# A change to a kernel

A Trainium2 kernel in Tile for eight cores. Each change is traced through the code before it is run; then its result is given, and at the end why.

## The reference

~~~python
import numpy as np
import jax
import jax.numpy as jnp
def _softmax(x, axis=-1):
    return jax.nn.softmax(x, axis=axis)
def _gelu(x):
    return jax.nn.gelu(x, approximate=True)
def _silu(x):
    return jax.nn.silu(x)
def _sigmoid(x):
    return jax.nn.sigmoid(x)
def _layernorm(x, axis=-1, eps=1e-05):
    m = jnp.mean(x, axis=axis, keepdims=True)
    v = jnp.var(x, axis=axis, keepdims=True)
    return (x - m) / jnp.sqrt(v + eps)
def _scatter_add(tgt, idx, src, axis=0):
    return tgt.at[idx].add(src)
def _segment_sum(src, seg, n):
    return jax.ops.segment_sum(src, seg, n)
kernel_name = 'mk_prb_d1_jaxref_r4_9d6eb3'
def setup_float32(seed: int=0):
    np.random.seed(seed)
    _w = jnp.asarray
    def _L0_attn_setup():
        import jax, jax.numpy as jnp
        import numpy as np
        N_HEAD = 16
        MA_K = 0.02
        LEAKY_SLOPE = 0.02
        NEG_INF = -1000000000.0
        def _heads(t, H):
            B, T, C = t.shape
            return t.reshape(B, T, H, C // H).transpose(0, 2, 1, 3)
        key = jax.random.key(0)
        k1, k2, k3, k4 = jax.random.split(key, 4)
        B, T, C = (2, 512, 256)
        x = jax.random.normal(k1, (B, T, C), dtype=jnp.float32)
        s = 1.0 / np.sqrt(C)
        W_attn = jax.random.normal(k2, (C, 2 * C), dtype=jnp.float32) * s
        W_k2 = jax.random.normal(k3, (C, C), dtype=jnp.float32) * s
        W_proj = jax.random.normal(k4, (C, C), dtype=jnp.float32) * s
        return {'x': x, 'W_attn': W_attn, 'W_k2': W_k2, 'W_proj': W_proj}
    _L0_attn_in = _L0_attn_setup()
    def _L0_ffn_setup():
        import jax, jax.numpy as jnp
        import numpy as np
        DIM = 256
        def _reference_tuple_inner(x, W_r, W_k, W_v, mu_r, mu_k):
            B, T, C = x.shape
            x_prev = jnp.concatenate([jnp.zeros((B, 1, C), x.dtype), x[:, :-1, :]], axis=1)
            xr = mu_r * x + (1.0 - mu_r) * x_prev
            xk = mu_k * x + (1.0 - mu_k) * x_prev
            r = jax.nn.sigmoid(jnp.einsum('btc,dc->btd', xr, W_r))
            k = jnp.einsum('btc,dc->btd', xk, W_k)
            k_act = jnp.square(jax.nn.relu(k))
            out = r * jnp.einsum('btc,dc->btd', k_act, W_v)
            new_state = x[:, -1, :]
            return (out, new_state)
        key = jax.random.key(0)
        ks = jax.random.split(key, 6)
        B, T, C = (8, 512, DIM)
        x = jax.random.normal(ks[0], (B, T, C), dtype=jnp.float32)
        s = 1.0 / np.sqrt(C)
        W_r = jax.random.uniform(ks[1], (C, C), jnp.float32, -s, s)
        W_k = jax.random.uniform(ks[2], (C, C), jnp.float32, -s, s)
        W_v = jax.random.uniform(ks[3], (C, C), jnp.float32, -s, s)
        mu_r = jax.random.uniform(ks[4], (C,), jnp.float32)
        mu_k = jax.random.uniform(ks[5], (C,), jnp.float32)
        return {'x': x, 'W_r': W_r, 'W_k': W_k, 'W_v': W_v, 'mu_r': mu_r, 'mu_k': mu_k}
    _L0_ffn_in = _L0_ffn_setup()
    _d = {'L0_attn_x': _L0_attn_in['x'], 'L0_attn_W_attn': _L0_attn_in['W_attn'], 'L0_attn_W_k2': _L0_attn_in['W_k2'], 'L0_attn_W_proj': _L0_attn_in['W_proj'], 'L0_ffn_W_r': _L0_ffn_in['W_r'], 'L0_ffn_W_k': _L0_ffn_in['W_k'], 'L0_ffn_W_v': _L0_ffn_in['W_v'], 'L0_ffn_mu_r': _L0_ffn_in['mu_r'], 'L0_ffn_mu_k': _L0_ffn_in['mu_k']}
    _x0 = _d['L0_attn_x']
    _d['L0_attn_x'] = jax.random.normal(jax.random.fold_in(jax.random.key(0), 1), (4, 2048, 256), dtype=_x0.dtype)
    del _x0
    return _d
def reference_float32(L0_attn_x, L0_attn_W_attn, L0_attn_W_k2, L0_attn_W_proj, L0_ffn_W_r, L0_ffn_W_k, L0_ffn_W_v, L0_ffn_mu_r, L0_ffn_mu_k):
    def _L0_attn_ref(x, W_attn, W_k2, W_proj):
        import jax, jax.numpy as jnp
        import numpy as np
        N_HEAD = 16
        MA_K = 0.02
        LEAKY_SLOPE = 0.02
        NEG_INF = -1000000000.0
        def _heads(t, H):
            B, T, C = t.shape
            return t.reshape(B, T, H, C // H).transpose(0, 2, 1, 3)
        B, T, C = x.shape
        H = N_HEAD
        d = C // H
        scale = 1.0 / jnp.sqrt(jnp.asarray(d, x.dtype))
        qk = x @ W_attn
        q, k = jnp.split(qk, 2, axis=-1)
        q = _heads(q, H)
        k = _heads(k, H)
        v = _heads(x, H)
        scores = jnp.einsum('bhtd,bhsd->bhts', q, k) * scale
        causal = jnp.tril(jnp.ones((T, T), dtype=bool))
        scores = jnp.where(causal, scores, NEG_INF)
        attn = jax.nn.softmax(scores, axis=-1)
        y = jnp.einsum('bhts,bhsd->bhtd', attn, v)
        e = v[:, :, 1:, :] - y[:, :, :-1, :]
        k2 = _heads(x[:, :-1, :] @ W_k2, H)
        q2 = q[:, :, 1:, :]
        qa = -jax.nn.leaky_relu(-q2 * scale, negative_slope=LEAKY_SLOPE)
        ka = jax.nn.sigmoid(MA_K * (k2 * scale))
        w = jnp.einsum('bhtd,bhsd->bhts', qa, ka)
        w = jnp.tril(w)
        y2 = jnp.einsum('bhts,bhsd->bhtd', w, e)
        y2 = jnp.concatenate([jnp.zeros_like(y2[:, :, :1, :]), y2], axis=2)
        def merge(t):
            return t.transpose(0, 2, 1, 3).reshape(B, T, C)
        return merge(y) @ W_proj + merge(y2) @ W_proj
    def _L0_ffn_ref(x, W_r, W_k, W_v, mu_r, mu_k):
        import jax, jax.numpy as jnp
        import numpy as np
        DIM = 256
        def _reference_tuple_inner(x, W_r, W_k, W_v, mu_r, mu_k):
            B, T, C = x.shape
            x_prev = jnp.concatenate([jnp.zeros((B, 1, C), x.dtype), x[:, :-1, :]], axis=1)
            xr = mu_r * x + (1.0 - mu_r) * x_prev
            xk = mu_k * x + (1.0 - mu_k) * x_prev
            r = jax.nn.sigmoid(jnp.einsum('btc,dc->btd', xr, W_r))
            k = jnp.einsum('btc,dc->btd', xk, W_k)
            k_act = jnp.square(jax.nn.relu(k))
            out = r * jnp.einsum('btc,dc->btd', k_act, W_v)
            new_state = x[:, -1, :]
            return (out, new_state)
        return _reference_tuple_inner(x, W_r, W_k, W_v, mu_r, mu_k)[0]
    x = L0_attn_x
    xn = _layernorm(x, axis=-1)
    x = x + _L0_attn_ref(xn, L0_attn_W_attn, L0_attn_W_k2, L0_attn_W_proj) + _L0_ffn_ref(xn, L0_ffn_W_r, L0_ffn_W_k, L0_ffn_W_v, L0_ffn_mu_r, L0_ffn_mu_k)
    return x
_drawn_inputs = setup_float32
def setup_float32(seed=0):
    import zlib
    import numpy as np
    out = dict(_drawn_inputs(seed))
    spreads = {}
    factors = {'L0_attn_W_k2': 64.0,
     'L0_ffn_W_r': 8.0,
     'L0_ffn_W_k': 8.0,
     'L0_ffn_W_v': 8.0,
     'L0_ffn_mu_r': 8.0,
     'L0_ffn_mu_k': 8.0,
     'L0_attn_W_attn': 8.0,
     'L0_attn_W_proj': 6.532}
    for name, (base, spread) in spreads.items():
        noise = np.random.default_rng([zlib.crc32(name.encode()), seed]).standard_normal(out[name].shape)
        drawn = base * np.exp(spread * noise) if base else spread * noise
        out[name] = jnp.asarray(drawn.astype(out[name].dtype))
    for name, factor in factors.items():
        out[name] = (out[name] * factor).astype(out[name].dtype)
    return out
def setup_inputs():
    return {k: jnp.asarray(v).astype(jnp.bfloat16) for k, v in setup_float32(0).items()}
def reference(**inputs):
    out = reference_float32(**{k: v.astype(jnp.float32) for k, v in inputs.items()})
    return jax.tree.map(lambda v: v.astype(jnp.bfloat16), out)
~~~

## The kernel

This version passes the check below.

~~~python
import collections
import contextlib
import ml_dtypes
import numpy as np
from concourse import mybir
import concourse.bass as bass
from concourse.kernels.custom_comms.mesh import tile_mesh_allgather_device, tile_mesh_alltoall_device
AF = mybir.ActivationFunctionType
ALU = mybir.AluOpType
AX = mybir.AxisListType
BF = mybir.dt.bfloat16
F32 = mybir.dt.float32
RG = [list(range(8))]
NEG = -1.0e30
class Ring:
    def __init__(self, n=3):
        self.n, self.i, self.free, self.pend = n, 0, [0.0] * n, []
    def take(self):
        s = self.i % self.n
        self.i += 1
        self.pend.append(s)
        return s
    def at(self, d=0):
        return self.free[(self.i + d) % self.n]
    def done(self, t):
        for s in self.pend:
            self.free[s] = t
        self.pend = []
class Lane:
    def __init__(self):
        self.q = collections.deque()
        self.ready = 0.0
def input_shard_spec():
    return {}
def kernel(tc, ins, outs):
    nc = tc.nc
    x = ins["L0_attn_x"]
    Wa, Wk2, Wp = ins["L0_attn_W_attn"], ins["L0_attn_W_k2"], ins["L0_attn_W_proj"]
    Wr, Wk, Wv = ins["L0_ffn_W_r"], ins["L0_ffn_W_k"], ins["L0_ffn_W_v"]
    mur, muk = ins["L0_ffn_mu_r"], ins["L0_ffn_mu_k"]
    out = outs[0]
    pid = nc.partition_id()
    b = pid // 2
    hf = pid % 2
    edge = np.ones((8, 16), np.float32)
    edge[0, 0:4] = 0.0
    edge_t = nc.inline_tensor(edge)
    bf = ml_dtypes.bfloat16
    r = np.arange(128)
    ident_t = nc.inline_tensor(np.eye(128, dtype=np.float32).astype(bf))
    pos = 64 * np.arange(2)[None, :, None] + (r % 64)[:, None, None]
    mlo_n = np.where(r[None, None, :] > pos, NEG, 0.0)
    mhi_n = np.where(r[None, None, :] < pos, NEG, 0.0)
    i64_n = ((r % 64)[:, None] == np.arange(64)[None, :]).astype(np.float32)
    mask_t = nc.inline_tensor(np.concatenate([mlo_n.reshape(128, 256), mhi_n.reshape(128, 256), i64_n], axis=1).astype(np.float32).astype(bf))
    kb_n = (r % 32 == 16).astype(np.float32)[:, None]
    sm_n = np.broadcast_to((r // 32)[:, None, None, None] == np.arange(4)[None, None, :, None], (128, 2, 4, 16)).reshape(128, 128)
    cf_t = nc.inline_tensor(np.concatenate([kb_n, sm_n.astype(np.float32)], axis=1).astype(np.float32))
    es = contextlib.ExitStack()
    with es:
        cst = es.enter_context(tc.sbuf_pool(name="cst", bufs=1))
        wk = es.enter_context(tc.sbuf_pool(name="wk", bufs=2))
        ptp = es.enter_context(tc.sbuf_pool(name="ptp", bufs=5))
        ps_m = es.enter_context(tc.psum_pool(name="ps_m", bufs=2))
        ps_e = es.enter_context(tc.psum_pool(name="ps_e", bufs=3))
        ps_v = es.enter_context(tc.psum_pool(name="ps_v", bufs=1))
        ring = Ring()
        def misc(shape, dt=F32):
            ring.take()
            return ps_e.tile(shape, dt, name="pe")
        xall = cst.tile([128, 4, 4, 256], BF, name="xall")
        xa = [xall[:, k] for k in range(4)]
        xv = [cst.tile([128, 4, 128], BF, name=f"xv{k}") for k in range(4)]
        wq_s = cst.tile([128, 2, 128], BF, name="wq_s")
        wk_s = cst.tile([128, 2, 128], BF, name="wk_s")
        wk2_s = cst.tile([128, 2, 128], BF, name="wk2_s")
        wp = cst.tile([128, 2, 256], BF, name="wp")
        def ld_x(k, eng):
            src = x[bass.ds(b, 1), 512 * k:512 * (k + 1), :].rearrange("o (i p) c -> p (o i) c", p=128)
            eng.dma_start(out=xa[k], in_=src)
        ident = cst.tile([128, 128], BF, name="ident")
        msk = cst.tile([128, 576], BF, name="msk")
        cf = cst.tile([128, 129], F32, name="cf")
        ld_x(0, nc.sync)
        nc.sync.dma_start(out=ident[:], in_=ident_t[:, :])
        nc.sync.dma_start(out=cf[:], in_=cf_t[:, :])
        nc.scalar.dma_start(out=wk_s[:], in_=Wa[:, bass.ds(hf * 128 + 256, 128)].rearrange("(c p) n -> p c n", p=128))
        nc.scalar.dma_start(out=wq_s[:], in_=Wa[:, bass.ds(hf * 128, 128)].rearrange("(c p) n -> p c n", p=128))
        nc.scalar.dma_start(out=msk[:], in_=mask_t[:, :])
        nc.scalar.dma_start(out=wk2_s[:], in_=Wk2[:, bass.ds(hf * 128, 128)].rearrange("(c p) n -> p c n", p=128))
        for k in range(4):
            if k:
                ld_x(k, nc.sync)
            src = x[bass.ds(b, 1), 512 * k:512 * (k + 1), bass.ds(hf * 128, 128)].rearrange("o (i p) c -> p (o i) c", p=128)
            nc.sync.dma_start(out=xv[k][:], in_=src)
        nc.sync.dma_start(out=wp[:], in_=Wp[:, :].rearrange("(c p) n -> p c n", p=128))
        wf_s = {}
        for nm, W in (("r", Wr), ("k", Wk), ("v", Wv)):
            t = cst.tile([128, 2, 256], BF, name=f"wf_s{nm}")
            nc.sync.dma_start(out=t[:], in_=W[:, :].rearrange("(c p) n -> p c n", p=128))
            wf_s[nm] = t
        mu_s = cst.tile([128, 2, 2], BF, name="mu_s")
        with nc.allow_non_contiguous_dma(reason="small"):
            nc.sync.dma_start(out=mu_s[:, 0, :], in_=mur[:].rearrange("(c p) -> p c", p=128))
            nc.sync.dma_start(out=mu_s[:, 1, :], in_=muk[:].rearrange("(c p) -> p c", p=128))
        xo = cst.tile([128, 4, 2, 256], BF, name="xo")
        for bb in range(4):
            src = x[bb, :, :].rearrange("(k t) d -> t k d", t=512)[bass.ds(pid * 64, 64), :, :]
            nc.sync.dma_start(out=xo[64 * (bb % 2):64 * (bb % 2) + 64, :, bb // 2, :], in_=src)
        xp = cst.tile([16, 256], BF, name="xp")
        nc.sync.dma_start(out=xp[0:4, :], in_=x[:, bass.ds((pid * 64 + 2047) % 2048, 1), :].rearrange("b o d -> (b o) d"))
        for k in range(1, 4):
            nc.sync.dma_start(out=xp[4 * k:4 * k + 4, :], in_=x[:, bass.ds(pid * 64 + (512 * k - 1), 1), :].rearrange("b o d -> (b o) d"))
        edge_s = cst.tile([16, 1], F32, name="edge_s")
        with nc.allow_non_contiguous_dma(reason="small"):
            nc.sync.dma_start(out=edge_s[:], in_=edge_t[bass.ds(pid, 1), :].rearrange("o p -> p o"))
        i64 = msk[:, 512:576]
        def mlo(x, q):
            return msk[64 * x:64 * x + 64, 128 * q:128 * q + 128]
        def mhi(x, q):
            return msk[64 * x:64 * x + 64, 256 + 128 * q:384 + 128 * q]
        kbias = cf[:, 0:1]
        smask = cf[:, 1:129]
        pads = {}
        for name in ("wkp", "wqp", "wk2p"):
            pads[name] = cst.tile([128, 2, 8, 32], BF, name=name)
            nc.vector.memset(pads[name][:], 0.0)
        wqp, wkp, wk2p = pads["wqp"], pads["wkp"], pads["wk2p"]
        def padw(dst, src):
            nc.vector.tensor_copy(dst[:, :, :, 0:16], src[:].rearrange("p c (h d) -> p c h d", d=16))
        mpad = cst.tile([128, 2, 4, 256], BF, name="mpad")
        nc.vector.memset(mpad[:], 0.0)
        phalf = cst.tile([128, 16], F32, name="phalf")
        nc.vector.memset(phalf[:], -0.5)
        vaug = [cst.tile([128, 4 * 8 * 17 + 32 - 17], BF, name=f"vaug{k}") for k in range(4)]
        for k in range(4):
            nc.gpsimd.memset(vaug[k][:, 16:544:17], 1.0)
            nc.gpsimd.memset(vaug[k][:, 544:], 0.0)
        vsh = cst.tile([128, 16, 128], BF, name="vsh")
        nc.gpsimd.memset(vsh[:, 15, :], 0.0)
        sbd = cst.tile([128, 4, 128], BF, name="sbd")
        qbd = [cst.tile([128, 4, 512], BF, name=f"qbd{G}") for G in range(2)]
        qbm = [cst.tile([128, 2, 512], BF, name=f"qbm{G}") for G in range(2)]
        for t in qbm:
            nc.vector.memset(t[:], 0.0)
        wqz = cst.tile([128, 2, 2, 8, 32], BF, name="wqz")
        ebt = [cst.tile([128, 128], BF, name=f"eb{i}") for i in range(2)]
        def late_memsets():
            for G in range(2):
                nc.gpsimd.memset(qbd[G][:], 0.0)
        def stats(src, n, parts, name):
            st = wk.tile([parts, n, 6], F32, name=name + "st")
            mv = cst.tile([parts, n, 2], F32, name=name + "mv")
            rs = cst.tile([parts, n], F32, name=name + "rs")
            def part(lo, hi):
                for i in range(lo, hi):
                    nc.vector.bn_stats(st[:, i, :], src[:, i, :])
                for i in range(lo, hi):
                    nc.vector.bn_aggr(mv[:, i, :], st[:, i, :])
            def fin():
                nc.vector.tensor_scalar(rs[:], mv[:, :, 1], 1e-5, None, op0=ALU.add)
                nc.gpsimd.tensor_tensor(rs[:], rs[:], phalf[0:parts, 0:n], op=ALU.pow)
            return mv, rs, part, fin
        xnT = [cst.tile([128, 2, 512], BF, name=f"xnT{k}") for k in range(4)]
        qT = [[cst.tile([128, 512], BF, name=f"qT{G}_{k}") for k in range(4)] for G in range(2)]
        qa = [[cst.tile([128, 512], BF, name=f"qa{G}_{k}") for k in range(4)] for G in range(2)]
        kT = [[cst.tile([128, 512], BF, name=f"kT{G}_{k}") for k in range(4)] for G in range(2)]
        kaT = [[cst.tile([128, 512], BF, name=f"kaT{G}_{k}") for k in range(4)] for G in range(2)]
        kat = [cst.tile([128, 4, 256], BF, name=f"kat{k}") for k in range(4)]
        vc = cst.tile([128, 16, 128], BF, name="vc")
        def prologue(k):
            mv, rs, part, fin = stats(xa[k], 4, 128, f"ln{k}")
            for i in (0, 2):
                part(i, i + 2)
                if k:
                    yield 0, 0, 850, 0
            fin()
            if k:
                yield 0, 0, 100, 1500
            if k == 0:
                padw(wkp, wk_s)
                padw(wqp, wq_s)
            xn = wk.tile([128, 4, 256], BF, name="xn")
            for i in range(4):
                nc.vector.tensor_scalar(xn[:, i, :], xa[k][:, i, :], mv[:, i, 0:1], rs[:, i:i + 1], op0=ALU.subtract, op1=ALU.mult)
                if k and i % 2 == 1:
                    yield 0, 0, 520, 0
            for i in range(4):
                nc.gpsimd.tensor_scalar(vc[:, 4 * k + i, :], xv[k][:, i, :], mv[:, i, 0:1], rs[:, i:i + 1], op0=ALU.subtract, op1=ALU.mult)
            nc.gpsimd.tensor_copy(vaug[k][:, 0:544].rearrange("p (i h d) -> p i h d", i=4, h=8)[:, :, :, 0:16], vc[:, 4 * k:4 * k + 4, :].rearrange("p i (h d) -> p i h d", d=16))
            yield
            for c in range(2):
                tp = misc([128, 512], BF)
                for i in range(4):
                    nc.tensor.transpose(tp[:, 128 * i:128 * i + 128], xn[:, i, 128 * c:128 * c + 128], ident[:])
                if k == 0 and c == 0:
                    nc.vector.tensor_copy(xnT[k][:, c, :], tp[:])
                else:
                    nc.scalar.copy(xnT[k][:, c, :], tp[:])
                yield
            def proj(w, G):
                pq = misc([128, 512], F32)
                for c in range(2):
                    nc.tensor.matmul(pq[:], w[:, c, 4 * G:4 * G + 4, :].rearrange("p h d -> p (h d)"), xnT[k][:, c, :], start=(c == 0), stop=(c == 1))
                return pq
            for G in range(2):
                pk = proj(wkp, G)
                nc.scalar.activation(kT[G][k][:], pk[:], AF.Identity, bias=kbias)
                yield
                pq = proj(wqp, G)
                if k == 0:
                    nc.vector.tensor_copy(qT[G][k][:], pq[:])
                else:
                    nc.scalar.copy(qT[G][k][:], pq[:])
                nc.scalar.activation(qa[G][k][:], pq[:], AF.Relu, scale=-0.245)
                ql = wk.tile([128, 512], BF, name="ql")
                nc.gpsimd.tensor_scalar(ql[:], qT[G][k][:], -0.005, 0.0, op0=ALU.mult, op1=ALU.add)
                nc.gpsimd.tensor_tensor(qa[G][k][:], qa[G][k][:], ql[:], op=ALU.add)
                yield
        def prologue2(k):
            for G in range(2):
                pk = misc([128, 512], F32)
                for c in range(2):
                    nc.tensor.matmul(pk[:], wk2p[:, c, 4 * G:4 * G + 4, :].rearrange("p h d -> p (h d)"), xnT[k][:, c, :], start=(c == 0), stop=(c == 1))
                nc.scalar.activation(kaT[G][k][:], pk[:], AF.Tanh, scale=0.0025)
                nc.gpsimd.tensor_scalar(kaT[G][k][:], kaT[G][k][:], 0.5, 0.5, op0=ALU.mult, op1=ALU.add)
                yield
            for i2 in range(2):
                pk = misc([128, 2, 256], F32)
                for ii in range(2):
                    i = 2 * i2 + ii
                    for c in range(2):
                        nc.tensor.matmul(pk[:, ii, :], xnT[k][:, c, 128 * i:128 * i + 128], wk2p[:, c, :, :].rearrange("p h d -> p (h d)"), start=(c == 0), stop=(c == 1))
                nc.scalar.activation(kat[k][:, 2 * i2:2 * i2 + 2, :], pk[:], AF.Tanh, scale=0.0025)
                nc.gpsimd.tensor_scalar(kat[k][:, 2 * i2:2 * i2 + 2, :], kat[k][:, 2 * i2:2 * i2 + 2, :], 0.5, 0.5, op0=ALU.mult, op1=ALU.add)
                yield
        ysb = [cst.tile([128, 4, 128], BF, name=f"ysb{k}") for k in range(4)]
        qbmd = set()
        def fill_qbm(k, G):
            if (k, G) in qbmd:
                return
            qbmd.add((k, G))
            eng = nc.vector if k == 0 else nc.gpsimd
            for g in range(4):
                eng.tensor_copy(qbm[G][32 * g:32 * g + 32, g % 2, :], qT[G][k][32 * g:32 * g + 32, :])
        def mdst(base):
            ap = bass.AP(tensor=base.tensor, offset=base.offset + 16, ap=[list(base.ap[0]), [64, 2], [160, 2]])
            return ap
        def max_items(a, n, G):
            items = []
            for i in range(a, a + n):
                k, ii = i // 4, i % 4
                L = 128 * (i + 1)
                nch = (L + 511) // 512
                mpt = wk.tile([128, 4, 4], F32, name="mpt", bufs=4)
                for c in range(nch):
                    w = min(512, L - 512 * c)
                    hs = [(0, 1, 2, 3)] if w <= 256 else [(0, 2), (1, 3)]
                    for gs in hs:
                        last = c == nch - 1
                        def pe(k=k, ii=ii, c=c, w=w, gs=gs, last=last):
                            pm = ps_m.tile([128, len(gs), 1024 // len(gs)], F32, name="pm")
                            half = len(gs) // 2
                            order = [(x * half + y, gs[x * half + y]) for y in range(half) for x in range(2)]
                            for n2, g in order:
                                rs = slice(64 * (g // 2), 64 * (g // 2) + 64)
                                nc.tensor.matmul(pm[:, n2, 0:w], qbm[G][rs, g % 2, 128 * ii:128 * ii + 128], kT[G][c][rs, 0:w], start=(n2 % half == 0), stop=True, skip_group_check=True)
                            if last:
                                for q in range(2):
                                    for n2, g in order:
                                        o = w - 128 + 64 * q
                                        nc.tensor.matmul(pm[:, n2, o:o + 64], mhi(g // 2, q), i64[64 * (g // 2):64 * (g // 2) + 64, :], start=False, stop=True, skip_group_check=True)
                            return pm
                        def dve(pm, i=i, c=c, w=w, gs=gs, mpt=mpt, nch=nch, last=last):
                            nc.vector.tensor_reduce(mpt[:, gs[0]:gs[-1] + 1:gs[1] - gs[0], c], pm[:, :, 0:w], axis=AX.X, op=ALU.max)
                            if last and gs[-1] == 3:
                                base = mpad[:, G, i % 4, :]
                                nc.vector.tensor_reduce(mdst(base), mpt[:, :, 0:nch].rearrange("p (x z) c -> p x z c", z=2), axis=AX.X, op=ALU.max, negate=True)
                        items.append((gs, pe, dve, 85 + 1.042 * w * len(gs), (len(gs) // 2) * (w + 128 * last)))
            return items
        def qaug(a, n, G):
            k, o = a // 4, 128 * (a % 4)
            qg = wk.tile([128, 2, 512], BF, name="qg", bufs=3)
            for z in range(2):
                pq = misc([128, 128 * n], F32)
                for c in range(2):
                    nc.tensor.matmul(pq[:], wqz[:, c, z, 4 * G:4 * G + 4, :].rearrange("p h d -> p (h d)"), xnT[k][:, c, o:o + 128 * n], start=(c == 0), stop=True, skip_group_check=c > 0)
                for ii in range(n):
                    nc.tensor.matmul(pq[:, 128 * ii:128 * ii + 128], mpad[:, G, (a + ii) % 4, 128 * z:128 * z + 128], ident[:], start=False, stop=True, skip_group_check=True)
                nc.scalar.copy(qg[:, z, 0:128 * n], pq[:])
            return qg
        pvb = ps_v.tile([128, 4, 4, 32], F32, name="pv")
        npv = [0]
        class ExpUnit:
            def __init__(self, a, n, G):
                self.a, self.n, self.G = a, n, G
                self.pv = None
                self.qg = None
                self.first = True
                segs = [(j, 0, n) for j in range(a)] + [(a + d, d, n - d) for d in range(n)]
                if n == 4:
                    segs[-2], segs[-1] = segs[-1], segs[-2]
                self.items = []
                cur, w = [], 0
                for (j, d, m) in segs:
                    if w + m > 4:
                        self.items.append(cur)
                        cur, w = [], 0
                    cur.append((j, d, m, w))
                    w += m
                self.items.append(cur)
                self.todo = [(st, gp) for st in range(len(self.items)) for gp in range(2)]
                self.left = len(self.todo)
                self.pts = {}
            def width(self, st):
                return 128 * sum(m for _, _, m, _ in self.items[st])
            def pick(self, gp):
                st = self.todo[0][0]
                for it in self.todo[0:2]:
                    if it[0] == st and it[1] != gp:
                        self.todo.remove(it)
                        return it
                return self.todo.pop(0)
            def kw(self, j, g):
                return kT[self.G][j // 4][64 * (g // 2):64 * (g // 2) + 64, 128 * (j % 4):128 * (j % 4) + 128]
            def pe(self, st, gp, inter):
                gs = (gp, gp + 2)
                out = []
                for g in gs:
                    ring.take()
                    out.append(ps_e.tile([128, 512], F32, name="pe"))
                mms = [(p, g, n, x) for p, g in zip(out, gs) for n, x in enumerate(self.items[st])]
                if inter:
                    mms.sort(key=lambda y: y[2])
                for p, g, n, (j, d, m, w) in mms:
                    q = self.qg[64 * (g // 2):64 * (g // 2) + 64, g % 2, :]
                    nc.tensor.matmul(p[:, 128 * w:128 * (w + m)], self.kw(j, g), q[:, 128 * d:128 * (d + m)], start=(n == 0), stop=True, skip_group_check=n > 0)
                for (j, d, m, w) in self.items[st]:
                    if j >= self.a:
                        for q in range(2):
                            for p, g in zip(out, gs):
                                o = 128 * w + 64 * q
                                nc.tensor.matmul(p[:, o:o + 64], mlo(g // 2, q), i64[64 * (g // 2):64 * (g // 2) + 64, :], start=False, stop=True, skip_group_check=True)
                return out
            def act(self, st, gp, ps):
                if st not in self.pts:
                    self.pts[st] = ptp.tile([128, 4, 512], BF, name="pt")
                w = self.width(st)
                for g2 in range(2):
                    nc.scalar.activation(self.pts[st][:, gp + 2 * g2, 0:w], ps[g2][:, 0:w], AF.Exp, scale=0.25)
            def pvmm(self, st, gp):
                a, n, G, pt = self.a, self.n, self.G, self.pts[st]
                if self.pv is None:
                    if n == 4 or npv[0] + n > 4:
                        npv[0] = 0
                    self.pv = pvb[:, npv[0]:npv[0] + n]
                    npv[0] += n
                for g in (gp, gp + 2):
                    for (j, d, m, w) in self.items[st]:
                        for ii in range(d, d + m):
                            o = 128 * (w + ii - d)
                            c = 17 * (8 * (j % 4) + 4 * G + g)
                            nc.tensor.matmul(self.pv[:, ii, g, :], pt[:, g, o:o + 128], vaug[j // 4][:, c:c + 32], start=self.first, stop=True, skip_group_check=True)
                            self.first = False
                self.left -= 1
                if self.left == 0:
                    k, o = a // 4, a % 4
                    rl = wk.tile([128, 4, 4, 1], F32, name="rl")
                    nc.vector.reciprocal(rl[:, 0:n], self.pv[:, :, :, 16:17])
                    nc.vector.tensor_tensor(ysb[k][:, o:o + n, 64 * G:64 * G + 64].rearrange("p i (g d) -> p i g d", d=16), self.pv[:, :, :, 0:16], rl[:, 0:n].to_broadcast([128, n, 4, 16]), op=ALU.mult)
                    return True
                return False
        sacc = [cst.tile([128, 128], F32, name=f"sacc{i}") for i in range(2)]
        zT = [cst.tile([128, 512], BF, name=f"zT{k}") for k in range(4)]
        ztok = [cst.tile([128, 4, 128], BF, name=f"ztok{z}") for z in range(2)]
        linw = {}
        def fill_qbd(k):
            for G in range(2):
                for g in range(4):
                    nc.gpsimd.tensor_copy(qbd[G][32 * g:32 * g + 32, g, :], qa[G][k][32 * g:32 * g + 32, :])
        def lin_w():
            while "v" not in done:
                yield 0, 0, 0, 1000
            for i in range(16):
                k, ii = i // 4, i % 4
                while ("p2", k) not in done or i > nz[0] + 2:
                    yield 0, 0, 0, 500
                if ii == 0:
                    fill_qbd(k)
                    yield 0, 0, 0, 4500
                wts = []
                for G in range(2):
                    pw = misc([128, 4, 128], F32)
                    nc.tensor.matmul(pw[:], kaT[G][k][:, 128 * ii:128 * ii + 128], qbd[G][:, :, 128 * ii:128 * ii + 128], start=True, stop=True)
                    wt = wk.tile([128, 4, 128], BF, name="wt", bufs=6)
                    nc.scalar.copy(wt[:], pw[:])
                    nc.gpsimd.affine_select(out=wt[:], in_=wt[:], compare_op=ALU.is_ge, fill=0.0, base=-1, pattern=[[0, 4], [1, 128]], channel_multiplier=-1)
                    wts.append(wt)
                    if G == 1:
                        linw[i] = wts
                    yield 260, 478, 0, 0
        nz = [0]
        def lin(i):
            k, ii = i // 4, i % 4
            while i not in linw:
                yield 0, 0, 0, 300
            eb = ebt[i % 2]
            nc.gpsimd.tensor_tensor(eb[:], ysb[k][:, ii, :], vsh[:, i, :], op=ALU.subtract)
            yield 0, 0, 0, 600
            if i < 15:
                pst = misc([128, 2, 64], F32)
                for G in range(2):
                    nc.tensor.matmul(pst[:, G, :], kat[k][:, ii, 128 * G:128 * G + 128], eb[:, 64 * G:64 * G + 64], start=(G == 0), stop=True, skip_group_check=True)
                sa = sacc[i % 2]
                if i == 0:
                    nc.scalar.copy(sa[:], pst[:].rearrange("p g d -> p (g d)"))
                else:
                    sd = wk.tile([128, 128], F32, name="sd")
                    nc.scalar.copy(sd[:], pst[:].rearrange("p g d -> p (g d)"))
                    nc.gpsimd.tensor_tensor(sa[:], sd[:], sacc[(i - 1) % 2][:], op=ALU.add)
                nc.gpsimd.tensor_tensor(sbd[:, i % 4, :], sa[:], smask, op=ALU.mult)
                yield 120, 160, 0, 0
            lin_z(i)
            nz[0] = i + 1
            yield 450, 160, 0, 500
            if i % 4 == 3:
                tp = misc([128, 512], BF)
                for i2 in range(4):
                    nc.tensor.transpose(tp[:, 128 * i2:128 * i2 + 128], ztok[k % 2][:, i2, :], ident[:])
                nc.scalar.copy(zT[k][:], tp[:])
                fin = Lane()
                fin.q.append(task(finish(k), ("fin", k)))
                lanes.insert(0, fin)
                yield 300, 478, 0, 0
        def lin_z(i):
            k, ii = i // 4, i % 4
            eb, wts = ebt[i % 2], linw[i]
            pz = misc([128, 128], F32)
            nc.tensor.matmul(pz[:], ident[:], ysb[k][:, ii, :], start=True, stop=True)
            if i > 0:
                for G in range(2):
                    nc.tensor.matmul(pz[:, 64 * G:64 * G + 64], qa[G][k][:, 128 * ii:128 * ii + 128], sbd[:, (i - 1) % 4, 64 * G:64 * G + 64], start=False, stop=True, skip_group_check=True)
            for h in range(8):
                nc.tensor.matmul(pz[:, 16 * h:16 * h + 16], wts[h // 4][:, h % 4, :], eb[:, 16 * h:16 * h + 16], start=False, stop=True, skip_group_check=True)
            nc.scalar.copy(ztok[k % 2][:, ii, :], pz[:])
        R = cst.tile([128, 8, 256], F32, name="R")
        def ffn():
            mu_f = cst.tile([128, 2, 2], F32, name="mu_f")
            mu1 = cst.tile([128, 2, 2], F32, name="mu1")
            nc.vector.tensor_copy(mu_f[:], mu_s[:])
            nc.vector.tensor_scalar(mu1[:], mu_f[:], -1.0, 1.0, op0=ALU.mult, op1=ALU.add)
            wT = {}
            for nm in ("r", "k", "v"):
                tp = misc([128, 2, 256], BF)
                for c in range(2):
                    for dd in range(2):
                        nc.tensor.transpose(tp[:, c, 128 * dd:128 * dd + 128], wf_s[nm][:, dd, 128 * c:128 * c + 128], ident[:])
                if nm == "v":
                    t = cst.tile([128, 2, 256], BF, name="wvT")
                    nc.scalar.mul(t[:], tp[:], 0.5)
                    wT["v"] = t
                else:
                    z = 0 if nm == "r" else 1
                    a = cst.tile([128, 2, 2, 256], BF, name=f"w{nm}T")
                    for c in range(2):
                        nc.scalar.activation(a[:, 0, c, :], tp[:, c, :], AF.Copy, scale=mu_f[:, z, c:c + 1])
                        nc.scalar.activation(a[:, 1, c, :], tp[:, c, :], AF.Copy, scale=mu1[:, z, c:c + 1])
                    wT[nm] = a
                yield
            xof = xo[:].rearrange("p k q d -> p (k q) d")
            mv, rs, part, fin = stats(xof, 8, 128, "lnf")
            mvp, rsp, partp, finp = stats(xp[:].unsqueeze(1), 1, 16, "lnp")
            partp(0, 1)
            finp()
            yield 0, 0, 500, 0
            for i in range(0, 8, 2):
                part(i, i + 2)
                yield 0, 0, 850, 0
            fin()
            nc.gpsimd.tensor_tensor(rsp[:], rsp[:], edge_s[:], op=ALU.mult)
            yield 0, 0, 100, 2000
            xof_n = cst.tile([128, 8, 256], BF, name="xof_n")
            for i in range(8):
                nc.vector.tensor_scalar(xof_n[:, i, :], xof[:, i, :], mv[:, i, 0:1], rs[:, i:i + 1], op0=ALU.subtract, op1=ALU.mult)
                if i % 2:
                    yield 0, 0, 520, 0
            xp_n = cst.tile([16, 256], BF, name="xp_n")
            nc.vector.tensor_scalar(xp_n[:], xp[:], mvp[:, 0, 0:1], rsp[:, 0:1], op0=ALU.subtract, op1=ALU.mult)
            xT = cst.tile([128, 2, 16, 64], BF, name="xT")
            xpT = cst.tile([128, 2, 16, 64], BF, name="xpT")
            for c in range(2):
                for q in range(2):
                    tp = misc([128, 8, 64], BF)
                    for i in range(4):
                        nc.tensor.transpose(tp[:, 2 * i:2 * i + 2, :].rearrange("p a b -> p (a b)"), xof_n[:, 4 * q + i, 128 * c:128 * c + 128], ident[:])
                    nc.scalar.copy(xT[:, c, 8 * q:8 * q + 8, :], tp[:])
                    yield
                tp = misc([128, 16], BF)
                nc.tensor.transpose(tp[:], xp_n[:, 128 * c:128 * c + 128], ident[0:16, 0:16])
                nc.vector.tensor_copy(xpT[:, c, :, 0], tp[:])
                nc.gpsimd.tensor_copy(xpT[:, c, :, 1:64], xT[:, c, :, 0:63])
            xs = [xT, xpT]
            kact = cst.tile([128, 2, 1024], BF, name="kact")
            for dd in range(2):
                for q in range(2):
                    pk = misc([128, 8, 64], F32)
                    n = 0
                    for s in range(2):
                        for c in range(2):
                            nc.tensor.matmul(pk[:], wT["k"][:, s, c, 128 * dd:128 * dd + 128], xs[s][:, c, 8 * q:8 * q + 8, :], start=(n == 0), stop=(n == 3))
                            n += 1
                    rk = wk.tile([128, 512], BF, name="rk")
                    nc.scalar.activation(rk[:], pk[:].rearrange("p a b -> p (a b)"), AF.Relu)
                    nc.gpsimd.tensor_tensor(kact[:, dd, 512 * q:512 * q + 512], rk[:], rk[:], op=ALU.mult)
                    yield
            for i2 in range(4):
                pr = misc([128, 2, 256], F32)
                for ii in range(2):
                    i = 2 * i2 + ii
                    n = 0
                    for s in range(2):
                        for c in range(2):
                            nc.tensor.matmul(pr[:, ii, :], xs[s][:, c, 2 * i:2 * i + 2, :].rearrange("p a b -> p (a b)"), wT["r"][:, s, c, :], start=(n == 0), stop=(n == 3))
                            n += 1
                th = wk.tile([128, 2, 256], F32, name="th", bufs=1)
                nc.scalar.activation(th[:], pr[:], AF.Tanh, scale=0.5)
                yield
                pf = misc([128, 2, 256], F32)
                for ii in range(2):
                    i = 2 * i2 + ii
                    for e in range(2):
                        nc.tensor.matmul(pf[:, ii, :], kact[:, e, 128 * i:128 * i + 128], wT["v"][:, e, :], start=(e == 0), stop=(e == 1))
                nc.vector.scalar_tensor_tensor(R[:, 2 * i2:2 * i2 + 2, :], th[:], 1.0, pf[:], op0=ALU.add, op1=ALU.mult)
                nc.gpsimd.tensor_tensor(R[:, 2 * i2:2 * i2 + 2, :], R[:, 2 * i2:2 * i2 + 2, :], xof[:, 2 * i2:2 * i2 + 2, :], op=ALU.add)
                yield
        zr = [cst.tile([128, 8, 64], BF, name=f"zr{k}") for k in range(4)]
        osb = [cst.tile([128, 2, 256], BF, name=f"osb{k}") for k in range(4)]
        every = [xall[:].rearrange("p k i c -> p (k i c)").rearrange("p (r f) -> p r f", r=8)] * 4
        def finish(k):
            yield 0, 0, 0, 300
            tile_mesh_alltoall_device(tc, zr[k][:], zT[k][:].rearrange("p (s t) -> p s t", s=8), replica_groups=RG)
            yield 0, 0, 0, 9000
            while "ffn" not in done:
                yield 0, 0, 0, 2000
            for q in range(2):
                po = misc([128, 256], F32)
                for b2 in range(2):
                    for h in range(2):
                        nc.tensor.matmul(po[64 * b2:64 * b2 + 64, :], zr[k][:, 4 * q + 2 * b2 + h, :], wp[:, h, :], start=(h == 0), stop=(h == 1))
                nc.vector.tensor_tensor(osb[k][:, q, :], po[:], R[:, 2 * k + q, :], op=ALU.add)
                yield 500, 0, 350, 0
            yield 0, 0, 0, 500
            tile_mesh_allgather_device(tc, every[k], osb[k][:].rearrange("p q d -> p (q d)"), "R p f -> S p R f", replica_groups=RG)
            yield 0, 0, 0, 9000
            for bb in range(4):
                q, b2 = bb // 2, bb % 2
                nc.sync.dma_start(
                    out=out[bb, 512 * k:512 * k + 512, :].rearrange("(r t) d -> t r d", t=64),
                    in_=every[k][64 * b2:64 * b2 + 64, :, 256 * q:256 * q + 256],
                )
        units = [(a, 4, G) for a in (0, 4, 8) for G in range(2)] + [(12, 4, 0), (12, 2, 1), (14, 2, 1)]
        done = set()
        pro, linl, ffnl, wl = Lane(), Lane(), Lane(), Lane()
        lanes = [pro, linl, wl, ffnl]
        def task(gen, tag):
            for c in gen:
                yield c
            done.add(tag)
        def with_wqz():
            nc.vector.memset(wqz[:], 0.0)
            for z in range(2):
                nc.vector.tensor_copy(wqz[:, :, z, z:8:2, 0:16], wq_s[:].rearrange("p c (h d) -> p c h d", d=16)[:, :, z:8:2, :])
        def vshift():
            nc.gpsimd.dma_start(out=vsh[0:127, :, :], in_=vc[1:128, :, :])
            nc.gpsimd.dma_start(out=vsh[127:128, 0:15, :], in_=vc[0:1, 1:16, :])
            padw(wk2p, wk2_s)
            late_memsets()
            yield 0, 0, 150, 0
        SEM = 190.0
        GHZ = 1.95
        class M:
            pe = act = dve = 0.0
            rg = [0.0] * 4
            row = False
            pm = [0.0, 0.0]
            pmi = 0
        m = M()
        def row_mm(g, cols, wait):
            t = max(m.pe, m.rg[g], wait)
            if not m.row:
                t = max(t, max(m.rg)) + 109
                m.row = True
            m.pe = t
            m.rg[g] = t + cols / GHZ
            return m.rg[g]
        def full_mm(dur, wait):
            t = max(m.pe, max(m.rg), wait) + (109 if m.row else 0)
            m.row = False
            m.pe = t + dur
            m.rg = [m.pe] * 4
            return m.pe
        def step(lane):
            while lane.q:
                w = ring.at()
                try:
                    c = next(lane.q[0])
                except StopIteration:
                    lane.q.popleft()
                    continue
                if c is None:
                    c = (430, 478, 0, 0)
                pe, act, dve, dly = c
                if pe:
                    e = full_mm(pe, w + SEM)
                else:
                    e = m.pe
                fin = e + SEM
                if act:
                    m.act = max(m.act, e + SEM) + act
                    fin = m.act
                if dve:
                    m.dve = max(m.dve, e + SEM) + dve
                    fin = max(fin, m.dve)
                ring.done(fin)
                lane.ready = fin + SEM + dly if pe or act or dve else max(lane.ready, e) + dly
                return True
            return False
        done.add(("p", 0))
        turns = 0
        with tc.manual_schedule(engines={mybir.EngineType.PE, mybir.EngineType.Activation, mybir.EngineType.DVE}):
            for _ in prologue(0):
                pass
            ring.done(0.0)
            for k in range(1, 4):
                pro.q.append(task(prologue(k), ("p", k)))
            pro.q.append(task(vshift(), "v"))
            for k in range(4):
                pro.q.append(task(prologue2(k), ("p2", k)))
            ffnl.q.append(task(ffn(), "ffn"))
            wl.q.append(task(lin_w(), "w"))
            with_wqz()
            ui = 0
            maxq = collections.deque()
            all_units = [ExpUnit(a, n, G) for a, n, G in units]
            expq = collections.deque(all_units)
            slot_user = {}
            pvfree = 0.0
            maxdone = {}
            cur = None
            pvq = collections.deque()
            while True:
                lanes = [l for l in lanes if l.q or l is linl]
                if not (ui < len(units) or maxq or expq or cur or pvq or any(l.q for l in lanes)):
                    break
                if not maxq and ui < len(units) and all(u is None or u.qg is not None for u in (slot_user.get((units[ui][2], i % 4)) for i in range(units[ui][0], units[ui][0] + units[ui][1]))):
                    a, n, G = units[ui]
                    for i in range(a, a + n):
                        slot_user[(G, i % 4)] = all_units[ui]
                    if a % 4 == 0 and G == 0 and a > 0:
                        while ("p", a // 4) not in done:
                            step(pro)
                    fill_qbm(a // 4, G)
                    its = max_items(a, n, G)
                    if ui + 1 < len(units) and ("p", units[ui + 1][0] // 4) in done:
                        fill_qbm(units[ui + 1][0] // 4, units[ui + 1][2])
                    for z, it in enumerate(its):
                        maxq.append((it, (a, G) if z == len(its) - 1 else None))
                    ui += 1
                if cur is None and expq and expq[0].qg is not None:
                    cur = expq.popleft()
                cand = []
                turns += 1
                assert turns < 5000
                now = m.pe
                if maxq:
                    w = max(now, m.pm[m.pmi] + SEM)
                    if not m.row:
                        w = max(w, max(m.rg)) + 109
                    cand.append((w - now - 0.5 * max(0.0, now + 1300 - m.dve), "max"))
                if cur is not None:
                    w = max(now, ring.at(0) + SEM, ring.at(1) + SEM - 250, cur.rdy)
                    if not m.row:
                        w = max(w, max(m.rg)) + 109
                    cand.append((w - now - 0.5 * max(0.0, now + 1300 - m.act) - 0, "exp"))
                for u in ([] if cur is None else []) + list(expq)[0:1]:
                    r = maxdone.get((u.a, u.G))
                    if u.qg is None and r is not None:
                        w = max(now, max(m.rg), ring.at(0) + SEM, r) + (109 if m.row else 0)
                        cand.append((w - now - 500, "qaug"))
                if pvq:
                    w = max(now, max(m.rg), pvq[0][0], pvfree if pvq[0][1].pv is None else 0.0) + (109 if m.row else 0)
                    np_ = len(pvq)
                    cand.append((w - now + 300 - 150 * np_ - (2000 if np_ >= 7 else 0), "pv"))
                for z, l in enumerate(lanes):
                    if not l.q:
                        continue
                    w = max(now, max(m.rg), ring.at(0) + SEM, l.ready) + (109 if m.row else 0)
                    age = max(0.0, now - l.ready)
                    back = (200 - 0 if l is pro else 200) - (0.12 if l is ffnl else 0.5) * age
                    cand.append((w - now + back, z))
                cost, what = min(cand, key=lambda c: c[0])
                if what == "max":
                    it, tag = maxq.popleft()
                    pm = it[1]()
                    e = max(row_mm(x, it[4], m.pm[m.pmi] + SEM) for x in range(2))
                    it[2](pm)
                    m.dve = max(m.dve, e + SEM) + it[3]
                    m.pm[m.pmi] = m.dve
                    m.pmi ^= 1
                    if tag:
                        maxdone[tag] = m.dve + 300
                elif what == "exp":
                    st, gp = cur.pick(None)
                    f = [ring.at(0), ring.at(1)]
                    ps = cur.pe(st, gp, f[1] + SEM <= max(m.pe, f[0] + SEM) + 140)
                    w = cur.width(st)
                    sl = list(ring.pend)
                    ring.pend = []
                    for z in range(2):
                        e = row_mm(z, w + (130 if st * 4 >= cur.a else 0), f[z] + SEM)
                        m.act = max(m.act, e + SEM) + 51 + 0.833 * w
                        ring.free[sl[z]] = m.act
                    cur.act(st, gp, ps)
                    pvq.append((m.act + SEM, cur, (st, gp)))
                    if not cur.todo:
                        cur = None
                elif what == "qaug":
                    u = expq[0]
                    w = ring.at()
                    u.qg = qaug(u.a, u.n, u.G)
                    e = full_mm(390 * u.n, w + SEM)
                    m.act = max(m.act, e + SEM) + 102 + 214 * u.n
                    ring.done(m.act)
                    u.rdy = m.act + SEM
                elif what == "pv":
                    for _ in range(2):
                        if not pvq or pvq[0][0] > m.pe + 300 or (pvq[0][1].pv is None and pvfree > m.pe):
                            if _:
                                break
                        r, u, it = pvq.popleft()
                        full_mm(27 * 2 * sum(x[2] for x in u.items[it[0]]), r)
                        if u.pvmm(*it):
                            m.dve = max(m.dve, m.pe + SEM) + 500
                            pvfree = m.dve + SEM
                            if u.G == 1:
                                for i in range(u.a, u.a + u.n):
                                    linl.q.append(task(lin(i), ("lin", i)))
                                linl.ready = max(linl.ready, m.dve + SEM)
                else:
                    step(lanes[what])
~~~

## The check

Each version is built for the chip and then run in the instruction-level simulator with its race detector on. The run must end, and the outputs must be finite and agree with the reference within bounds. A version can fail by a data race, a semaphore race, a deadlock, NaN or inf, wrong values, a read of memory that it has not written, or a refusal by the build. The simulator fills memory that was never written with NaN and refuses most reads of bytes that still belong to an earlier tile. Tile gives a tile its slot at its first write; tiles of one tag take their slots in the order in which the code first writes them, while other ready work may be reordered; a deadlock over slots is found when the kernel is built.

## Change 1, to the kernel above

~~~diff
--- before.py
+++ after.py
@@ -558,7 +558,7 @@
                     out=out[bb, 512 * k:512 * k + 512, :].rearrange("(r t) d -> t r d", t=64),
                     in_=every[k][64 * b2:64 * b2 + 64, :, 256 * q:256 * q + 256],
                 )
-        units = [(a, 4, G) for a in (0, 4, 8) for G in range(2)] + [(12, 4, 0), (12, 2, 1), (14, 2, 1)]
+        units = [(a, 2, G) for a in range(0, 16, 2) for G in range(2)]
         done = set()
         pro, linl, ffnl, wl = Lane(), Lane(), Lane(), Lane()
         lanes = [pro, linl, wl, ffnl]
@@ -696,7 +696,12 @@
                         continue
                     w = max(now, max(m.rg), ring.at(0) + SEM, l.ready) + (109 if m.row else 0)
                     age = max(0.0, now - l.ready)
-                    back = (200 - 0 if l is pro else 200) - (0.12 if l is ffnl else 0.5) * age
+                    back = 200 - (0.12 if l is ffnl else 0.5) * age
+                    kn = (units[ui - 1][0] if ui else 0) // 4 + 1
+                    if l is pro and kn < 4 and ("p", kn) not in done:
+                        back = -200 - 1.0 * age
+                    if l is ffnl and ("p", 1) not in done:
+                        back = 5000
                     cand.append((w - now + back, z))
                 cost, what = min(cand, key=lambda c: c[0])
                 if what == "max":
~~~

### Trace

1. The hunks.
 - Hunk 1 replaces `units`: sixteen units of two query blocks, (0,2,0),(0,2,1),(2,2,0)…(14,2,1). It touches `mpad` slots, `mpt`, `qg`, `pt`, `pe`, the halves of `pvb`, and `ysb` columns.
 - Hunk 2 alters lane costs only: `pro` is urgent until chunk `kn` is ready, and `ffnl` gets 5000 until ("p",1) is done. It moves issue order, not operands.

2. Are the score items right for n=2? For a=0, `segs` is (0,0,2),(1,1,1), giving one item of width 3*128=384. For a=2 the items are [(0,0,2,w0),(1,0,2,w2)] and [(2,0,2,w0),(3,1,1,w2)]. For a=14 there are 7 full items and a last one of 384 columns. `act` reads `ps[g2][:, 0:w]`, all written. The mask lands on the first 128 columns of a diagonal segment, which is query block j. Only `start=(n == 0)` clears bits, so later segments overwrite and the mask adds, as the Trainium skill's PSUM page states. Each `p` is written from one row tile only.

3. Is `qaug` right at a=2? `o = 128 * (a % 4)` is 256, with 256 columns inside 512, and mpad slots 2 and 3. `qg[:, z, 0:128 * n]` covers columns 0..255, and the scores read `d+m` up to 2 blocks. Closed by those bounds.

4. Can `mpad` be overwritten early? Unit (4,2,0) reuses slots 0 and 1 of (0,2,0). `all(u is None or u.qg is not None ...)` holds it until that qaug is emitted. If this stalls `ui`, the owner's maxima are done and it reaches `expq[0]`, so a candidate exists.

5. Is `qbm[G]` refilled under its readers? During (2,2,1), the lookahead fills `qbm[0]` for chunk 1. The last readers of chunk 0 were in (2,2,0), and `not maxq` means all were emitted. The current unit reads `qbm[1]`. At (2,2,0) the lookahead is (0,1), already in `qbmd`. `while ("p", a // 4) not in done` still precedes chunks 1, 2 and 3.

6. Does sharing `pvb` spoil sums? It is 4*4*32*4 = 2048 bytes, one bank. `npv` goes 0→2→4, then resets, so units alternate halves. The next unit's `start=self.first` clears bits over the whole bank, as that page warns. `pvq` is first in, first out, so the earlier unit has finished accumulating, and its reciprocal and product were emitted at `self.left == 0`. Clearing bits keeps data. Tile orders same-bank accesses within this tile. `rl[:, 0:n]` is written and read over the same range.

7. Slots. At most `cur` and `expq[0]` hold an unfinished `qg`; there are 3. `mpt` has 4 and a unit uses 2. `pt` has 5: could six be alive across short units? Past six queued entries, the pv cost drops by 2000 on top of 150 per entry. Five live pts need nine or ten entries, roughly 7–9 us of modeled ACT work. A `pvfree` block is about 3 us by the model. Even one early sixth pt needs PE to reach its pv before running out of three `pe` tiles. Not excluded by an exact count, but unlikely.

8. `lin(i)` needs both halves of `ysb`. It is queued only under `u.G == 1`, after (a,·,0) in the FIFO, with i ascending. `wt` stays at 6 through `i > nz[0] + 2`.

9. `every` aliases `xall` four times. Can an allgather destroy input still to be normalized? `lin_w` waits for "v", which is queued after prologues 1..3, and `finish` follows `lin(3)`. All `xa` reads precede it in program order.

10. Can finish(1)'s allgather be issued between finish(0)'s allgather and its output DMAs, which follow a `yield 0, 0, 0, 9000`? Tile would preserve that wrong order. No line forbids it; modeled time separates them. Exp work between chunks is about 25, 40 and 54 us, but a lin backlog or a late "ffn" could bunch finishes 0 and 1. Hunk 2 holds ffn only until p1, which is itself made urgent, so its delay is short. Pro is advanced too. The exact order needs the whole cost model and is not established here; this remains open.

11. Hunk 2's indexing: `ui=0` gives kn=1, and the last chunk gives kn=4, excluded by `kn < 4`. Progress remains since 5000 is finite. Exp turns total 144 and max items 144, while polls advance `ready`, well below 5000 turns.

12. No certain fault follows. The riskiest new access is the alternate-half `pvb` use, closed by the FIFO and the emitted DVE reads. The remaining possible failure is bunched finishes giving wrong values, then a pt-slot deadlock. The forecast is a pass.

Verdict before the run: it passes the check (chance of passing: 68 in 100).

### Result

The version gave wrong values.

~~~text
AssertionError: relative error 5.100308e-01 > 2e-2
assert 0.5100307861167382 < 0.02
~~~

## Trying a fix

Step 10 found this fault: finish(1)'s allgather likely rewrote the shared `every` before finish(0)'s output DMAs were issued. Relative error 5.100308e-01 against 2e-2 fits one chunk replaced. With the shared `every` kept, a repair must put each chunk's output DMAs before the next allgather in program order.

~~~diff
--- before.py
+++ after.py
@@ -551,4 +551,6 @@
                 yield 500, 0, 350, 0
             yield 0, 0, 0, 500
+            while k > 0 and ("fin", k - 1) not in done:
+                yield 0, 0, 0, 500
             tile_mesh_allgather_device(tc, every[k], osb[k][:].rearrange("p q d -> p (q d)"), "R p f -> S p R f", replica_groups=RG)
             yield 0, 0, 0, 9000
~~~

`task` adds ("fin", k - 1) only after the four output DMAs are issued, so every later allgather follows the reads of the shared buffer. The waits form a chain from chunk 3 to chunk 0 and cannot cycle. A 9000 delay costs about 18 polls per waiting chunk, small against 5000 turns. The polls use no tile and advance no modeled engine. The remaining risk is a different value fault behind the same error. Chance of passing: 87 in 100.

The patched version passed the check.

The pass bears out that finishes met between an allgather and its stores; neither it nor the size of the error shows which chunks met or how many were replaced, and the patched version was not run on a chip. The patch cures the fault and keeps both hunks. It gives up the freedom to emit allgathers in another chunk order. "about 18 polls per waiting chunk" is too low where finishes bunch: chunk 3 may wait through three 9000 delays, about 54 polls.

## Why change 1 failed

The rule is from the language: Tile orders conflicting accesses to a tile as the code emits them, so it faithfully keeps a wrong sequence and no race is reported. Before the change, nothing but the emission order that the cost model happened to give kept each gather ahead of the next with its stores between. A chip would be harmed too, since the wrong order is in the program.

The trace in hindsight. Step 10 reached the exact place, then leaned on "modeled time separates them" and left the question open, and step 12 forecast a pass. The quoted clause was false for this version, and the forecast with it.

Unchecked was what the delay does. `lane.ready = ... max(lane.ready, e) + dly` and `cost, what = min(cand, key=lambda c: c[0])` show that a delayed lane is merely dearer, and may still be taken or passed over. Finishes also share the gate `while "ffn" not in done`, so several can pass it close together, and each is a separate lane through `lanes.insert(0, fin)`. With no code keeping two finishes apart, a change that reorders almost every step deserved a low chance.

Step 12 also ranked `pvb` as the riskiest access, although step 6 had closed it. The slot deadlock of step 7 did not occur: the build succeeded, and the patched version keeps those same units.

To carry over. When a change reorders generator lanes, list each buffer that several lanes share and look for a `yield` between its write and its last read. A modeled delay is no order, and Tile keeps whatever order is emitted for conflicting accesses to a tile.
